# A change to a kernel

A Trainium2 kernel in raw Bass. Each change is traced through the code before it is run; then its result is given, and at the end why.

## The inputs

From the reference program:

~~~python
kernel_name = 'mk_early_fusion_d1_tok_img256_r4_0d6dc0'
~~~

The reference program's inputs, by name, type and shape:

~~~text
x: float32 [2, 64, 128, 64]
txt: float32 [2, 128, 64]
L0_tok_W: float32 [64, 1152]
L0_attn_W_qkv: float32 [64, 192]
L0_attn_b_qkv: float32 [192]
L0_attn_W_out: float32 [64, 64]
L0_attn_b_out: float32 [64]
L0_ffn_ln1_w: float32 [64]
L0_ffn_ln2_w: float32 [64]
L0_ffn_wq: float32 [64, 64]
L0_ffn_wk: float32 [32, 64]
L0_ffn_wv: float32 [32, 64]
L0_ffn_wo: float32 [64, 64]
L0_ffn_router_w: float32 [8, 64]
L0_ffn_w1: float32 [8, 170, 64]
L0_ffn_w2: float32 [8, 64, 170]
L0_ffn_w3: float32 [8, 170, 64]
~~~

## The kernel

This version passes the check below.

~~~python
from contextlib import ExitStack
import concourse.bass as bass
from concourse import mybir
F32 = mybir.dt.float32
F32R = mybir.dt.float32r
BF16 = mybir.dt.bfloat16
U32 = mybir.dt.uint32
ALU = mybir.AluOpType
ACT = mybir.ActivationFunctionType
AX = mybir.AxisListType
P = 128
B, C, T, V = 2, 64, 128, 64
PATCH, STRIDE = 16, 8
NBLK = T // STRIDE + 1
NPATCH = T // STRIDE
NF = 2 * (PATCH // 2 + 1)
RUN = 4
TOK = V * NPATCH
TXT = 128
L = TOK + TXT
TILES = L // P
GT = 3
GROUPS = TILES // GT
NG = B * GROUPS
NT = B * TILES
GW = GT * P
NH, NKV, HD = 4, 2, 16
NE, HID = 8, 170
NCH = NE * HID
PAIRS = NE // 2
CUT = (0, 114, 226, 340)
CHUNKS = PAIRS * 3
HIDP = 114
SCORE_ROWS = 66
WCOLS = 2 * NCH + NE
LN_SCALE = 2.0 ** 40
LN2_20 = 20 * 0.6931471805599453
NEG = -1e30
PRING = 4
def chunk(c):
    return (c // 3) * 2 * HID + CUT[c % 3], CUT[c % 3 + 1] - CUT[c % 3]
def s1_units(tile):
    n = (tile % TILES + 1) * P
    return [(h, k, min(512, n - k), k + 512 >= n) for k in range(0, n, 512) for h in range(NH)]
def s1_chunks(tile):
    return -(-(tile % TILES + 1) * P // 512)
def wave(groups, stages):
    return [(stages[k], groups[s - k]) for s in range(len(groups) + len(stages) - 1)
            for k in reversed(range(len(stages))) if 0 <= s - k < len(groups)]
def merged(main, side):
    order = [((i + 0.5) / len(main), 0, item) for i, item in enumerate(main)]
    order += [((i + 0.5) / len(side), 1, item) for i, item in enumerate(side)]
    return [item for _, _, item in sorted(order, key=lambda x: x[:2])]
def maxima_items(tiles):
    items, waiting = [], []
    for t in tiles:
        units = len(s1_units(t))
        for i in range(units):
            items.append(("max", t, i))
            if i == units // 2 and waiting:
                items.append(("max_row", waiting.pop()))
        waiting.append(t)
    return items + [("max_row", t) for t in waiting]
def attention_items(n, side):
    steps = GT * (n % GROUPS) + GT
    items = []
    for j in range(steps):
        items += [("score", n, j, h) for h in range(NH)]
        if j:
            items.append(("weigh", n, j - 1))
    items += [("weigh", n, steps - 1), ("y_copy", n), ("y_turn", n)]
    return merged(items, side)
def plan():
    g = [list(range(GROUPS * b, GROUPS * b + GROUPS)) for b in range(B)]
    stages_a = ["a_stats", "a_norm", "a_qkv", "a_sums", "a_kv"]
    stages_b = ["b_out", "b_norm", "b_turn", "b_qkv", "b_rope", "b_split", "b_qk"]
    stages_w = ["w_turn", "w_out", "w_norm", "w_split", "w_route"]
    tiles = [list(range(GT * n, GT * n + GT)) for n in range(NG)]
    order = [("tokens", 0)] + wave(g[0], stages_a) + [("kv", 0), ("tokens", 1)] + wave(g[0], stages_b)
    order += maxima_items(tiles[0])
    side = wave(g[1], stages_a) + [("kv", 1)] + wave(g[1], stages_b)
    first = attention_items(0, maxima_items(tiles[1])) + attention_items(1, maxima_items(tiles[2])) + attention_items(2, [])
    order += merged(first, side)
    order += maxima_items(tiles[3])
    order += attention_items(3, maxima_items(tiles[4])) + attention_items(4, maxima_items(tiles[5]))
    order += attention_items(5, wave(g[0], stages_w))
    return order + wave(g[1], stages_w)
def build(nc, x, txt, w_tok, qkv_w, qkv_b, w_vT, out_w, out_b, ln1, ln2, w_ffn, woT, routerT, w1T, w3T, w2T, dft, consts, out):
    with ExitStack() as ctx:
        def sb(name, shape, dt=F32):
            return ctx.enter_context(nc.sbuf_tensor(name, shape, dt))
        def sem(name):
            return ctx.enter_context(nc.semaphore(name))
        X = sb("X", [P, B, NBLK, RUN, V])
        early = sb("early", [P, 2 * NG * GW])
        Wt = early[0:NF, 0:C * C].rearrange("p (o c) -> p o c", c=C)
        xnT = early[0:C + 1, 0:NG * GW].rearrange("p (n q) -> p n q", n=NG)
        q2T = early[0:C, NG * GW:2 * NG * GW].rearrange("p (n q) -> p n q", n=NG)
        work = sb("work", [P, 16 * GT * C])
        WR = work[:, 0:WCOLS]
        cut = lambda first, k, pat, **kw: work[:, first * GT * C:(first + 2 * k) * GT * C].rearrange(pat, s=2, c=C, **kw)
        SQ = cut(0, 1, "p (s t c) -> p s t c", t=GT)
        QK2 = cut(2, 2, "p (s t a c) -> p s t a c", t=GT, a=2)
        Q4 = cut(6, 1, "p (s t c) -> p s t c", t=GT)
        KK = cut(8, 2, "p (s t a c) -> p s t a c", t=GT, a=2)
        Q2 = cut(12, 1, "p (s t c) -> p s t c", t=GT)
        HN = cut(14, 1, "p (s t c) -> p s t c", t=GT)
        WH = sb("WH", [P, WCOLS], F32R)
        WL = sb("WL", [P, WCOLS], F32R)
        W2 = sb("W2", [HIDP, CHUNKS, P])
        G = sb("G", [P, 2, RUN, 64])
        dft_sb = sb("dft_sb", [NF, PATCH])
        cst = sb("cst", [P, 128 + 2 * TILES * HD + NE])
        ident = cst[:, 0:128]
        cos = cst[:, 128:128 + TILES * HD].rearrange("p (t e) -> p t e", e=HD)
        sin = cst[:, 128 + TILES * HD:128 + 2 * TILES * HD].rearrange("p (t e) -> p t e", e=HD)
        iota = cst[:, 128 + 2 * TILES * HD:128 + 2 * TILES * HD + NE]
        identb = sb("identb", [P, P], BF16)
        maskb = sb("maskb", [P, P], BF16)
        bias = sb("bias", [P, 5])
        b_eps5, b_eps6, b_zero, b_20, b_eps11 = (bias[:, i:i + 1] for i in range(5))
        ln1_sb = sb("ln1_sb", [C, 1])
        ln2_sb = sb("ln2_sb", [P, 1])
        Wqkv = sb("Wqkv", [C + 1, 192])
        wmean = sb("wmean", [C + 1, 2])
        WvT = sb("WvT", [C, C + 1])
        Wout = sb("Wout", [C, C])
        bout = sb("bout", [C + 1, C])
        WVO = sb("WVO", [C + 1, C])
        KVS = sb("KVS", [C, B, C])
        KVST = sb("KVST", [C, B, C])
        KVO = sb("KVO", [C, B, C])
        Wffn = sb("Wffn", [C, P])
        WoT = sb("WoT", [C, C])
        st = sb("st", [P, NG, 64])
        kst = sb("kst", [C, B, 4])
        KVA = sb("KVA", [P, B, C + 1])
        BN = sb("BN", [P, NG, GT, 6])
        MV = sb("MV", [P, NG, GT, 2])
        H = sb("H", [P, NT, C])
        D = sb("D", [P, NT, C])
        V1 = sb("V1", [P, 2, GT, C + 1])
        feat = sb("feat", [P, 2, GW])
        hfm = feat[:, :, :].rearrange("p s q -> p (s q)")[:, 0:TOK // 2]
        hnT = feat[0:C, :, :]
        yT = feat[0:C, :, :]
        QKs = sb("QKs", [P, 2, GT, 6, HD])
        RT = sb("RT", [P, 2, 2, GT, 6, HD])
        HL = sb("HL", [P, 2, GT, 6, 4, HD], F32R)
        QT = sb("QT", [SCORE_ROWS, NH, NT * P], F32R)
        KT = sb("KT", [SCORE_ROWS, NKV, NT * P], F32R)
        VA = sb("VA", [P, NT, NKV, 32])
        MXC = sb("MXC", [P, NT, NH, 3])
        NM = sb("NM", [P, NT, NH])
        ML = sb("ML", [P, NT, NH, 2], F32R)
        Xf = X[:, :, :, :, :].rearrange("p b k r v -> p (b k r v)")
        PR = Xf[:, 0:PRING * NH * GW].rearrange("p (s h q) -> p s h q", s=PRING, h=NH)
        yo = PRING * NH * GW
        YS = Xf[:, yo:yo + 2 * GW].rearrange("p (s q) -> p s q", s=2)
        YN = Xf[:, yo + 2 * GW:yo + 2 * GW + NT * C].rearrange("p (t h e) -> p t h e", h=NH, e=HD)
        FL = sb("FL", [P, 2, GT, 2, C], F32R)
        FT = sb("FT", [P, NG, GW], F32R)
        RL = sb("RL", [P, NT, NE])
        TOP = sb("TOP", [P, NT, NE])
        IDX = sb("IDX", [P, NT, NE], U32)
        IDF = sb("IDF", [P, NT, 2])
        WA = sb("WA", [P, NT, NE])
        WB = sb("WB", [P, NT, NE])
        SI = Xf[0:HIDP, 0:3 * GW].rearrange("p (s q) -> p s q", s=3)
        HH = Xf[0:HIDP, 3 * GW:6 * GW].rearrange("p (s q) -> p s q", s=3)
        YW = Xf[:, 6 * GW:6 * GW + 3 * NE * C].rearrange("p (s e c) -> p s e c", s=3, e=NE)
        bank = [ctx.enter_context(nc.psum_tensor(f"bank{i}", [P, 512], F32)) for i in range(8)]
        names = """s_x0 s_x1 s_wtok s_cst s_wa s_wf s_w2 s_txt s_out
            g_ready g_done c_bf c_bias c_ones w_split w_small w_rows w2_zero wvo_ready wvo_done bout_zero
            tok_done h_fm h_tp h_copied a_var a_rstd a_xn a_tp a_xT a_qk a_v a_sqr a_vc a_r a_q4 a_kk a_n2 a_rq a_q2n
            a_kv a_kvs a_q2tp a_q2T p_c p_rc p_kvs p_tp p_kvT p_kvo p_kvoS
            b_o b_h1 b_var b_rstd b_rr b_hn b_h2 b_tp b_hT b_q b_qkc b_rt b_hl b_qt b_qT b_kT
            s_done s_max s_nm s_ml s_mt s_mT st_done e_done m_done pv_done y_cp y_tp y_n
            w_tp w_yT w_o w_h w_ss w_rs w_fl w_ft w_fT w_r w_lg w_e w_wt
            m_a m_b m_s m_h m_y m_yw m_tr
            ve_chain ac_chain po_chain""".split()
        z = {n: sem(n) for n in names}
        block = ctx.enter_context(nc.Block())
        order = plan()
        def follow(stages):
            for kind, *args in order:
                if kind in stages:
                    stages[kind](*args)
        def linker(eng, chain):
            count = [0]
            def link(ins):
                count[0] += 1
                ins.then_inc(chain, 1)
                eng.wait_ge(chain, count[0])
            return link
        def bc(ap, shape):
            return ap.unsqueeze(len(ap.shape)).to_broadcast(shape)
        def tiles(n):
            return slice(GT * n, GT * n + GT)
        @block.sync
        def _(sp):
            sp.dma_start(dft_sb[:, :], dft).then_inc(z["s_wtok"], 16)
            sp.dma_start(Wt[:, :, :], w_tok).then_inc(z["s_wtok"], 16)
            for b in range(B):
                xb = x[b].rearrange("c (k h r) v -> h c k r v", h=2, r=RUN)
                for h in range(2):
                    sp.dma_start(X[64 * h:64 * h + 64, b, 0:NBLK - 1, :, :], xb[h]).then_inc((z["s_x0"], z["s_x1"])[b], 16)
                last = x[b][:, T - 1:T, :]
                for h in range(2):
                    for r in range(RUN):
                        sp.dma_start(X[64 * h:64 * h + 64, b, NBLK - 1, r:r + 1, :], last).then_inc((z["s_x0"], z["s_x1"])[b], 16)
            for n in range(NG):
                b, g = divmod(n, GROUPS)
                sp.wait_ge(z["m_tr"], GT * n + GT)
                sp.dma_start(out[b, GW * g:GW * g + GW, :].rearrange("(t p) c -> p t c", p=P), H[:, tiles(n), :]).then_inc(z["s_out"], 16)
            sp.wait_ge(z["s_out"], 16 * NG)
        @block.gpsimd
        def _(po):
            link = linker(po, z["po_chain"])
            po.memset(bias[:, 0:1], 1e-5)
            po.memset(bias[:, 1:2], 1e-6)
            po.memset(bias[:, 2:3], 0.0)
            po.memset(bias[:, 4:5], 1e-11)
            po.memset(bias[:, 3:4], LN2_20).then_inc(z["c_bias"], 1)
            link(po.memset(identb[:, :], 0.0))
            link(po.memset(maskb[:, :], 0.0))
            po.affine_select(out=identb[:, :], in_=identb[:, :], compare_op=ALU.not_equal, fill=1.0, base=0,
                             pattern=[[-1, P]], channel_multiplier=1).then_inc(z["c_bf"], 1)
            po.affine_select(out=maskb[:, :], in_=maskb[:, :], compare_op=ALU.is_ge, fill=NEG, base=0,
                             pattern=[[-1, P]], channel_multiplier=1).then_inc(z["c_bf"], 1)
            po.memset(W2[:, :, :], 0.0).then_inc(z["w2_zero"], 1)
            po.memset(bout[:, :], 0.0).then_inc(z["bout_zero"], 1)
            link(po.memset(VA[:, :, :, :], 0.0))
            po.memset(VA[:, :, :, HD:HD + 1], 1.0)
            po.memset(V1[:, :, :, C:C + 1], 1.0).then_inc(z["c_ones"], 1)
            def a_sums(n):
                r = st[:, n, 21:27].rearrange("p (t two) -> p t two", two=2)
                q, k = QK2[:, n % 2, :, 0, :], QK2[:, n % 2, :, 1, :]
                po.wait_ge(z["a_sqr"], n + 1)
                po.tensor_tensor(Q4[:, n % 2, :, :], q, q, ALU.mult).then_inc(z["a_q4"], 1)
                po.wait_ge(z["a_r"], n + 1)
                if n >= 2:
                    po.wait_ge(z["a_kv"], n - 1)
                link(po.tensor_tensor(KK[:, n % 2, :, 0, :], k, bc(r[:, :, 1], [P, GT, C]), ALU.mult))
                po.tensor_tensor(KK[:, n % 2, :, 1, :], KK[:, n % 2, :, 0, :], KK[:, n % 2, :, 0, :], ALU.mult).then_inc(z["a_kk"], 1)
            def b_rope(n):
                g = n % GROUPS
                s = n % 2
                shape = [P, GT, 6, HD // 2]
                cb = cos[:, GT * g:GT * g + GT, :].unsqueeze(2).to_broadcast([P, GT, 6, HD])
                sn = sin[:, GT * g:GT * g + GT, :].unsqueeze(2)
                po.wait_ge(z["b_qkc"], 2 * n + 2)
                if n >= 2:
                    po.wait_ge(z["b_hl"], n - 1)
                po.tensor_tensor(RT[:, s, 0], QKs[:, s], cb, ALU.mult)
                po.tensor_tensor(RT[:, s, 1, :, :, 0:8], QKs[:, s, :, :, 8:16], sn[:, :, :, 0:8].to_broadcast(shape), ALU.mult)
                link(po.tensor_tensor(RT[:, s, 1, :, :, 8:16], QKs[:, s, :, :, 0:8], sn[:, :, :, 8:16].to_broadcast(shape), ALU.mult))
                po.tensor_tensor(RT[:, s, 0], RT[:, s, 0], RT[:, s, 1], ALU.add).then_inc(z["b_rt"], 1)
            def max_split(t, i):
                if i < len(s1_units(t)) - 1:
                    return
                po.wait_ge(z["s_nm"], t + 1)
                link(po.tensor_copy(ML[:, t, :, 0], NM[:, t, :]))
                po.tensor_tensor(ML[:, t, :, 1], NM[:, t, :], ML[:, t, :, 0], ALU.subtract).then_inc(z["s_ml"], 1)
            steps = [0]
            def causal(n, j, h):
                if h < NH - 1:
                    return
                steps[0] += 1
                if j >= GT * (n % GROUPS):
                    q0 = P * (j - GT * (n % GROUPS))
                    po.wait_ge(z["e_done"], NH * steps[0])
                    dia = PR[:, (steps[0] - 1) % PRING, :, q0:q0 + P]
                    po.affine_select(out=dia, in_=dia, compare_op=ALU.is_ge, fill=0.0, base=0,
                                     pattern=[[0, NH], [1, P]], channel_multiplier=-1).then_inc(z["m_done"], 1)
            def w_norm(n):
                po.wait_ge(z["w_ss"], n + 1)
                po.tensor_tensor(H[:, tiles(n), :], H[:, tiles(n), :], D[:, tiles(n), :], ALU.add).then_inc(z["w_h"], 1)
            follow({"a_sums": a_sums, "b_rope": b_rope, "max": max_split, "score": causal, "w_norm": w_norm})
            for n in range(NG):
                for r in range(GT):
                    t = GT * n + r
                    y = YW[:, t % 3]
                    po.wait_ge(z["m_yw"], t + 1)
                    link(po.tensor_tensor(y[:, 0:4, :], y[:, 0:4, :], y[:, 4:8, :], ALU.add))
                    link(po.tensor_tensor(y[:, 0:2, :], y[:, 0:2, :], y[:, 2:4, :], ALU.add))
                    link(po.tensor_tensor(y[:, 0, :], y[:, 0, :], y[:, 1, :], ALU.add))
                    ins = po.tensor_tensor(H[:, t, :], H[:, t, :], y[:, 0, :], ALU.add)
                    ins.then_inc(z["m_tr"], 1)
        @block.scalar
        def _(ac):
            link = linker(ac, z["ac_chain"])
            ac.dma_start(cst[:, :], consts).then_inc(z["s_cst"], 16)
            ac.dma_start(Wqkv[0:C, :], qkv_w).then_inc(z["s_wa"], 16)
            ac.dma_start(Wqkv[C:C + 1, :], qkv_b).then_inc(z["s_wa"], 16)
            ac.dma_start(WvT[:, :], w_vT).then_inc(z["s_wa"], 16)
            ac.dma_start(Wout[:, :], out_w).then_inc(z["s_wa"], 16)
            ac.dma_start(Wffn[:, :], w_ffn).then_inc(z["s_wa"], 16)
            ac.dma_start(WoT[:, :], woT).then_inc(z["s_wa"], 16)
            ac.dma_start(ln1_sb[:, :], ln1).then_inc(z["s_wa"], 16)
            ac.wait_ge(z["bout_zero"], 1)
            ac.dma_start(bout[C:C + 1, :], out_b).then_inc(z["s_wa"], 16)
            for b in range(B):
                ac.dma_start(H[:, TILES * (b + 1) - 1, :], txt[b]).then_inc(z["s_txt"], 16)
            for h in range(2):
                rows = slice(64 * h, 64 * h + 64)
                ac.dma_start(ln2_sb[rows, :], ln2).then_inc(z["s_wf"], 16)
                ac.dma_start(WR[rows, 0:NCH], w1T).then_inc(z["s_wf"], 16)
                ac.dma_start(WR[rows, NCH:2 * NCH], w3T).then_inc(z["s_wf"], 16)
                ac.dma_start(WR[rows, 2 * NCH:WCOLS], routerT).then_inc(z["s_wf"], 16)
            ac.wait_ge(z["w2_zero"], 1)
            w2v = w2T.rearrange("(q two) h c -> two h q c", two=2)
            W2v = W2[:, :, :].rearrange("h (q k) c -> h k q c", k=3)
            a, m = CUT[1], HID - CUT[1]
            ac.dma_start(W2v[0:a, 0, :, 0:C], w2v[0, 0:a]).then_inc(z["s_w2"], 16)
            ac.dma_start(W2v[0:m, 1, :, 0:C], w2v[0, a:HID]).then_inc(z["s_w2"], 16)
            ac.dma_start(W2v[m:2 * m, 1, :, C:P], w2v[1, 0:m]).then_inc(z["s_w2"], 16)
            ac.dma_start(W2v[0:a, 2, :, C:P], w2v[1, m:HID]).then_inc(z["s_w2"], 16)
            ac.wait_ge(z["c_bias"], 1)
            ac.preload_act_table_set("natural_log_exp_and_others")
            def rsqrt(dst, src, tmp, scale, eps):
                link(ac.activation(tmp, src, ACT.Ln, bias=eps, scale=scale))
                return ac.activation(dst, tmp, ACT.Exp, bias=b_zero, scale=-0.5)
            def rsqrt_tiny(dst, src, tmp, rows=P):
                link(ac.activation(tmp, src, ACT.Ln, bias=b_zero[0:rows], scale=LN_SCALE))
                return ac.activation(dst, tmp, ACT.Exp, bias=b_20[0:rows], scale=-0.5)
            def tokens(b):
                ac.wait_ge(z["tok_done"], b + 1)
                for half in range(2):
                    rows = slice(C * half, C * half + C)
                    ac.activation(hfm[rows, :].rearrange("p (v k) -> p v k", k=NPATCH),
                                  bank[6][rows, :].rearrange("p (k v) -> p v k", k=NPATCH), ACT.Copy).then_inc(z["h_fm"], 1)
                ac.wait_ge(z["h_tp"], b + 1)
                ac.activation(H[:, TILES * b:TILES * b + 8, :].rearrange("p (h t) c -> p h t c", h=2),
                              bank[7][:, :].rearrange("p (t h c) -> p h t c", t=4, h=2), ACT.Copy).then_inc(z["h_copied"], 1)
            def a_stats(n):
                ac.wait_ge(z["a_var"], n + 1)
                rsqrt(st[:, n, 12:15], MV[:, n, :, 1], st[:, n, 9:12], 1.0, b_eps5).then_inc(z["a_rstd"], 1)
            def a_norm(n):
                ac.wait_ge(z["a_tp"], n + 1)
                ac.activation(xnT[0:C, n, :], bank[6][0:C, 0:GW], ACT.Copy).then_inc(z["a_xT"], 1)
            def a_qkv(n):
                if n == 0:
                    ac.wait_ge(z["c_ones"], 1)
                    ac.wait_ge(z["w_split"], 1)
                if n >= 2:
                    ac.wait_ge(z["a_q2n"], n - 1)
                    ac.wait_ge(z["a_kv"], n - 1)
                ac.wait_ge(z["a_qk"], n + 1)
                ac.activation(QK2[:, n % 2, :, :, :].rearrange("p t a c -> p (t a c)"), bank[7][:, 0:GT * P], ACT.Square).then_inc(z["a_sqr"], 1)
                ac.wait_ge(z["a_v"], n + 1)
                ac.activation(V1[:, n % 2, :, 0:C], bank[6][:, 0:GT * C].rearrange("p (t c) -> p t c", c=C), ACT.Copy).then_inc(z["a_vc"], 1)
            def a_sums(n):
                ac.wait_ge(z["a_n2"], n + 1)
                rsqrt_tiny(st[:, n, 33:36], st[:, n, 27:30], st[:, n, 30:33]).then_inc(z["a_rq"], 1)
            def a_kv(n):
                ac.wait_ge(z["a_q2tp"], n + 1)
                ac.activation(q2T[:, n, :], bank[6][0:C, 0:GW], ACT.Copy).then_inc(z["a_q2T"], 1)
            def kv(b):
                ac.wait_ge(z["p_c"], b + 1)
                rsqrt_tiny(kst[:, b, 2:3], kst[:, b, 0:1], kst[:, b, 1:2], C).then_inc(z["p_rc"], 1)
            def b_out(n):
                ac.wait_ge(z["b_var"], n + 1)
                rsqrt(st[:, n, 18:21], MV[:, n, :, 1], st[:, n, 15:18], 1 + 1e-6, b_eps11).then_inc(z["b_rr"], 1)
                rsqrt(st[:, n, 12:15], MV[:, n, :, 1], st[:, n, 9:12], 1.0, b_eps5).then_inc(z["b_rstd"], 1)
            def b_turn(n):
                ac.wait_ge(z["b_tp"], n + 1)
                ac.activation(hnT[:, n % 2, :], bank[6][0:C, 0:GW], ACT.Copy).then_inc(z["b_hT"], 1)
            def b_qkv(n):
                ac.wait_ge(z["b_q"], n + 1)
                if n >= 2:
                    ac.wait_ge(z["b_rt"], n - 1)
                q = bank[7][:, 0:GT * P].rearrange("p (t c) -> p t c", c=P)
                ac.activation(QKs[:, n % 2, :, :, :].rearrange("p t h e -> p t (h e)"), q[:, :, 0:96], ACT.Copy).then_inc(z["b_qkc"], 1)
                ac.activation(VA[:, tiles(n), :, 0:HD], q[:, :, 96:128].rearrange("p t (v e) -> p t v e", e=HD), ACT.Copy).then_inc(z["b_qkc"], 1)
            def b_qk(n):
                for t in range(GT * n, GT * n + GT):
                    ac.wait_ge(z["b_qt"], t + 1)
                    ac.activation(QT[0:64, :, t * P:t * P + P], bank[6][0:64, :].rearrange("p (h q) -> p h q", h=NH), ACT.Copy).then_inc(z["b_qT"], 1)
            units = [0]
            def score(n, j, h):
                q0 = max(0, P * (j - GT * (n % GROUPS)))
                u = units[0]
                units[0] += 1
                step = u // NH
                if step >= PRING and h == 0:
                    ac.wait_ge(z["pv_done"], step - PRING + 1)
                ac.wait_ge(z["st_done"], u + 1)
                ac.activation(PR[:, step % PRING, h, q0:GW], bank[2 + u % 3][:, q0:GW], ACT.Exp,
                              bias=b_zero, scale=HD ** -0.5).then_inc(z["e_done"], 1)
            def y_copy(n):
                ac.wait_ge(z["pv_done"], units[0] // NH)
                if n >= 2:
                    ac.wait_ge(z["y_tp"], n - 1)
                ac.activation(YS[:, n % 2, :], bank[5][:, 0:GW], ACT.Copy).then_inc(z["y_cp"], 1)
            def w_turn(n):
                ac.wait_ge(z["w_tp"], n + 1)
                ac.activation(yT[:, n % 2, :], bank[6][0:C, 0:GW], ACT.Copy).then_inc(z["w_yT"], 1)
            def w_out(n):
                ac.wait_ge(z["w_ss"], n + 1)
                rsqrt(st[:, n, 33:36], st[:, n, 27:30], st[:, n, 30:33], 1 / C, b_eps6).then_inc(z["w_rs"], 1)
            def w_split(n):
                ac.wait_ge(z["w_ft"], n + 1)
                ac.activation(FT[:, n, :], bank[6][:, 0:GW], ACT.Copy).then_inc(z["w_fT"], 1)
            def w_route(n):
                ac.wait_ge(z["w_lg"], n + 1)
                ac.activation(RL[:, tiles(n), :], RL[:, tiles(n), :], ACT.Exp, bias=b_zero).then_inc(z["w_e"], 1)
            follow({"tokens": tokens, "a_stats": a_stats, "a_norm": a_norm, "a_qkv": a_qkv, "a_sums": a_sums, "a_kv": a_kv,
                    "kv": kv, "b_out": b_out, "b_turn": b_turn, "b_qkv": b_qkv, "b_qk": b_qk, "score": score,
                    "y_copy": y_copy, "w_turn": w_turn, "w_out": w_out, "w_split": w_split, "w_route": w_route})
            u = 0
            for n in range(NG):
                for c in range(CHUNKS):
                    m = chunk(c)[1]
                    ac.wait_ge(z["m_a"], u + 1)
                    if u >= 3:
                        ac.wait_ge(z["m_h"], u - 2)
                    ac.activation(SI[0:m, u % 3, :], bank[u % 2][0:m, 0:GW], ACT.Silu, bias=b_zero[0:m]).then_inc(z["m_s"], 1)
                    u += 1
        @block.vector
        def _(ve):
            link = linker(ve, z["ve_chain"])
            ve.wait_ge(z["g_ready"], 1)
            for h in range(2):
                for a in range(2):
                    src = bank[2 + a][64 * h:64 * h + 64, :].rearrange("p (o j h r) -> p h j r o", o=32, j=2, h=2)[:, h]
                    ins = ve.tensor_copy(G[64 * h:64 * h + 64, :, :, 32 * a:32 * a + 32], src)
            ins.then_inc(z["g_done"], 1)
            ve.memset(xnT[C:C + 1, :, :], 1.0)
            ve.wait_ge(z["s_wa"], 16 * 8)
            qk = Wqkv[:, 0:P].rearrange("p (a c) -> p a c", a=2)
            link(ve.tensor_reduce(wmean[:, :], qk, AX.X, ALU.add))
            link(ve.tensor_scalar(wmean[:, :], wmean[:, :], -1 / C, None, ALU.mult))
            ve.tensor_tensor(qk, qk, bc(wmean[:, :], [C + 1, 2, C]), ALU.add)
            ve.tensor_scalar(Wffn[:, :], Wffn[:, :], ln1_sb[:, 0:1], None, ALU.mult).then_inc(z["w_small"], 1)
            ve.wait_ge(z["wvo_ready"], 1)
            ve.tensor_tensor(WVO[:, :], bank[6][0:C + 1, P:P + C], bout[:, :], ALU.add).then_inc(z["wvo_done"], 1)
            ve.wait_ge(z["s_wf"], 16 * 8)
            link(ve.tensor_scalar(WR[:, :], WR[:, :], ln2_sb[:, 0:1], None, ALU.mult))
            link(ve.tensor_copy(WH[:, :], WR[:, :]))
            ve.tensor_tensor(WL[:, :], WR[:, :], WH[:, :], ALU.subtract).then_inc(z["w_split"], 1)
            def stats(n, done):
                for r in range(GT):
                    ins = ve.bn_stats(BN[:, n, r, :], H[:, GT * n + r, :])
                link(ins)
                for r in range(GT):
                    ins = ve.bn_aggr(MV[:, n, r, :], BN[:, n, r, :])
                ins.then_inc(done, 1)
            def normalised(n, dst, rstd, done):
                for r in range(GT):
                    ins = ve.tensor_scalar(dst(r), H[:, GT * n + r, :], MV[:, n, r, 0:1], st[:, n, rstd + r:rstd + r + 1], ALU.subtract, ALU.mult)
                ins.then_inc(done, 1)
            def a_stats(n):
                ve.wait_ge(z["h_copied"], n // GROUPS + 1)
                if n % GROUPS == GROUPS - 1:
                    ve.wait_ge(z["s_txt"], 16 * B)
                stats(n, z["a_var"])
            def a_norm(n):
                ve.wait_ge(z["a_rstd"], n + 1)
                normalised(n, lambda r: D[:, GT * n + r, :], 12, z["a_xn"])
            def a_sums(n):
                r = st[:, n, 21:27]
                ve.wait_ge(z["a_sqr"], n + 1)
                link(ve.tensor_reduce(st[:, n, 15:21], QK2[:, n % 2, :, :, :].rearrange("p t a c -> p (t a) c"), AX.X, ALU.add))
                link(ve.tensor_scalar(r, st[:, n, 15:21], 1e-7, None, ALU.add))
                ve.reciprocal(r, r).then_inc(z["a_r"], 1)
                ve.wait_ge(z["a_r"], n + 1)
                rq = r.rearrange("p (t two) -> p t two", two=2)[:, :, 0]
                ve.wait_ge(z["a_q4"], n + 1)
                link(ve.tensor_reduce(st[:, n, 27:30], Q4[:, n % 2, :, :], AX.X, ALU.add))
                link(ve.tensor_tensor(st[:, n, 27:30], st[:, n, 27:30], rq, ALU.mult))
                link(ve.tensor_tensor(st[:, n, 27:30], st[:, n, 27:30], rq, ALU.mult))
                ve.tensor_scalar(st[:, n, 27:30], st[:, n, 27:30], 1e-24, None, ALU.max).then_inc(z["a_n2"], 1)
            def a_kv(n):
                b, g = divmod(n, GROUPS)
                rq = st[:, n, 21:27].rearrange("p (t two) -> p t two", two=2)[:, :, 0]
                ve.wait_ge(z["a_rq"], n + 1)
                link(ve.tensor_tensor(st[:, n, 36:39], st[:, n, 33:36], rq, ALU.mult))
                if n >= 2:
                    ve.wait_ge(z["a_q2tp"], n - 1)
                for r in range(GT):
                    ins = ve.tensor_scalar(Q2[:, n % 2, r, :], QK2[:, n % 2, r, 0, :], st[:, n, 36 + r:37 + r], None, ALU.mult)
                ins.then_inc(z["a_q2n"], 1)
                ve.wait_ge(z["a_kv"], n + 1)
                if g == 0:
                    ins = ve.tensor_copy(KVA[:, b, :], bank[7][:, 0:C + 1])
                else:
                    ve.wait_ge(z["a_kvs"], n)
                    ins = ve.tensor_tensor(KVA[:, b, :], KVA[:, b, :], bank[7][:, 0:C + 1], ALU.add)
                ins.then_inc(z["a_kvs"], 1)
            def kv(b):
                ve.wait_ge(z["a_kvs"], GROUPS * (b + 1))
                ve.tensor_scalar(kst[:, b, 0:1], KVA[C:P, b, C:C + 1], 1e-24, None, ALU.max).then_inc(z["p_c"], 1)
                ve.wait_ge(z["p_rc"], b + 1)
                ve.tensor_scalar(KVS[:, b, :], KVA[0:C, b, 0:C], kst[:, b, 2:3], L ** -0.5, ALU.mult, ALU.mult).then_inc(z["p_kvs"], 1)
                ve.wait_ge(z["p_tp"], b + 1)
                ve.tensor_copy(KVST[:, b, :], bank[6][0:C, 0:C]).then_inc(z["p_kvT"], 1)
                ve.wait_ge(z["p_kvo"], b + 1)
                ve.tensor_copy(KVO[:, b, :], bank[7][0:C, 0:C]).then_inc(z["p_kvoS"], 1)
                if b == 0:
                    ve.memset(QT[64:66, :, :].bitcast(F32), 0.0)
                    ve.memset(KT[64:66, :, :].bitcast(F32), 1.0).then_inc(z["w_rows"], 1)
            def b_out(n):
                ve.wait_ge(z["b_o"], n + 1)
                ve.tensor_tensor(H[:, tiles(n), :], H[:, tiles(n), :], bank[7][:, 0:GT * C].rearrange("p (t c) -> p t c", c=C), ALU.add).then_inc(z["b_h1"], 1)
                ve.wait_ge(z["b_h1"], n + 1)
                stats(n, z["b_var"])
            def b_norm(n):
                ve.wait_ge(z["b_rr"], n + 1)
                if n >= 2:
                    ve.wait_ge(z["b_tp"], n - 1)
                normalised(n, lambda r: HN[:, n % 2, r, :], 18, z["b_hn"])
                ve.wait_ge(z["b_rstd"], n + 1)
                normalised(n, lambda r: D[:, GT * n + r, :], 12, z["b_h2"])
            def b_split(n):
                s = n % 2
                ve.wait_ge(z["b_rt"], n + 1)
                if n >= 2:
                    ve.wait_ge(z["b_qt"], GT * (n - 1))
                link(ve.tensor_copy(HL[:, s, :, :, 0, :], RT[:, s, 0]))
                link(ve.tensor_tensor(HL[:, s, :, :, 1, :], RT[:, s, 0], HL[:, s, :, :, 0, :], ALU.subtract))
                for slot in range(2):
                    ve.tensor_copy(HL[:, s, :, 0:NH, 2 + slot, :], HL[:, s, :, 0:NH, 1 - slot, :])
                ve.tensor_copy(HL[:, s, :, NH:6, 2:4, :].rearrange("p t h a e -> p t h (a e)"),
                               HL[:, s, :, NH:6, 0:2, :].rearrange("p t h a e -> p t h (a e)")).then_inc(z["b_hl"], 1)
            def b_qk(n):
                for t in range(GT * n, GT * n + GT):
                    ve.wait_ge(z["b_qt"], t + 1)
                    ve.tensor_copy(KT[0:64, :, t * P:t * P + P], bank[7][0:64, 0:NKV * P].rearrange("p (h q) -> p h q", h=NKV)).then_inc(z["b_kT"], 1)
            unit = [0]
            def row_max(t, i):
                h, k, w, _ = s1_units(t)[i]
                u = unit[0]
                unit[0] += 1
                ve.wait_ge(z["s_done"], u + 1)
                ve.tensor_reduce(MXC[:, t, h, k // 512:k // 512 + 1], bank[u % 2][:, 0:w], AX.X, ALU.max, negate=True).then_inc(z["s_max"], 1)
                if i == len(s1_units(t)) - 1:
                    ve.wait_ge(z["s_max"], unit[0])
                    ve.tensor_reduce(NM[:, t, :], MXC[:, t, :, 0:s1_chunks(t)], AX.X, ALU.min).then_inc(z["s_nm"], 1)
            def max_row(t):
                ve.wait_ge(z["s_mt"], t + 1)
                ve.tensor_copy(QT[64:66, :, t * P:t * P + P], bank[6][0:2, :].rearrange("p (h q) -> p h q", h=NH)).then_inc(z["s_mT"], 1)
            def y_turn(n):
                ve.wait_ge(z["y_tp"], n + 1)
                y = bank[7][:, 0:GT * P].rearrange("p (t h e) -> p t h e", t=GT, h=NH)
                rs = st[:, n, 40:52].rearrange("p (t h) -> p t h", t=GT)
                link(ve.reciprocal(rs, y[:, :, :, HD]))
                ve.tensor_tensor(YN[:, tiles(n), :, :], y[:, :, :, 0:HD], bc(rs, [P, GT, NH, HD]), ALU.mult).then_inc(z["y_n"], 1)
            def w_out(n):
                ve.wait_ge(z["w_o"], n + 1)
                link(ve.tensor_tensor(D[:, tiles(n), :], D[:, tiles(n), :], bank[7][:, 0:GT * C].rearrange("p (t c) -> p t c", c=C), ALU.add))
                for r in range(GT):
                    x2 = D[:, GT * n + r, :]
                    ins = ve.tensor_tensor_reduce(SQ[:, n % 2, r, :], x2, x2, 1.0, 0.0, ALU.mult, ALU.add, st[:, n, 27 + r:28 + r])
                ins.then_inc(z["w_ss"], 1)
            def w_norm(n):
                ve.wait_ge(z["w_rs"], n + 1)
                ve.wait_ge(z["w_h"], n + 1)
                for r in range(GT):
                    x2 = D[:, GT * n + r, :]
                    ins = ve.tensor_scalar(x2, x2, st[:, n, 33 + r:34 + r], None, ALU.mult)
                link(ins)
                if n >= 2:
                    ve.wait_ge(z["w_ft"], n - 1)
                link(ve.tensor_copy(FL[:, n % 2, :, 0, :], D[:, tiles(n), :]))
                ve.tensor_tensor(FL[:, n % 2, :, 1, :], D[:, tiles(n), :], FL[:, n % 2, :, 0, :], ALU.subtract).then_inc(z["w_fl"], 1)
            def w_route(n):
                t3 = tiles(n)
                ve.wait_ge(z["w_r"], n + 1)
                lg = bank[7][:, 0:GT * NE].rearrange("p (t e) -> p t e", e=NE)
                link(ve.tensor_reduce(st[:, n, 52:55], lg, AX.X, ALU.max, negate=True))
                ve.tensor_tensor(RL[:, t3, :], lg, bc(st[:, n, 52:55], [P, GT, NE]), ALU.add).then_inc(z["w_lg"], 1)
                ve.wait_ge(z["w_e"], n + 1)
                ve.tensor_reduce(st[:, n, 55:58], RL[:, t3, :], AX.X, ALU.add)
                for t in range(GT * n, GT * n + GT):
                    ins = ve.max(TOP[:, t, :], RL[:, t, :])
                link(ins)
                for t in range(GT * n, GT * n + GT):
                    ins = ve.max_index(IDX[:, t, :], TOP[:, t, :], RL[:, t, :])
                link(ins)
                ve.tensor_copy(IDF[:, t3, :], IDX[:, t3, 0:2])
                link(ve.tensor_tensor(st[:, n, 58:61], TOP[:, t3, 0], TOP[:, t3, 1], ALU.add))
                link(ve.scalar_tensor_tensor(out=st[:, n, 58:61], in0=st[:, n, 55:58], scalar=1e-9, in1=st[:, n, 58:61],
                                             op0=ALU.mult, op1=ALU.add))
                link(ve.reciprocal(st[:, n, 58:61], st[:, n, 58:61]))
                for t in range(GT * n, GT * n + GT):
                    ve.tensor_scalar(WA[:, t, :], iota, IDF[:, t, 0:1], TOP[:, t, 0:1], ALU.is_equal, ALU.mult)
                    ins = ve.tensor_scalar(WB[:, t, :], iota, IDF[:, t, 1:2], TOP[:, t, 1:2], ALU.is_equal, ALU.mult)
                link(ins)
                link(ve.tensor_tensor(WA[:, t3, :], WA[:, t3, :], WB[:, t3, :], ALU.add))
                ve.tensor_tensor(WA[:, t3, :], WA[:, t3, :], bc(st[:, n, 58:61], [P, GT, NE]), ALU.mult).then_inc(z["w_wt"], 1)
            follow({"a_stats": a_stats, "a_norm": a_norm, "a_sums": a_sums, "a_kv": a_kv, "kv": kv, "b_out": b_out, "b_norm": b_norm,
                    "b_split": b_split, "b_qk": b_qk, "max": row_max, "max_row": max_row, "y_turn": y_turn,
                    "w_out": w_out, "w_norm": w_norm, "w_route": w_route})
            ve.wait_ge(z["w_wt"], NG)
            u = 0
            for n in range(NG):
                for c in range(CHUNKS):
                    m = chunk(c)[1]
                    ve.wait_ge(z["m_s"], u + 1)
                    ve.wait_ge(z["m_b"], u + 1)
                    if u >= 3:
                        ve.wait_ge(z["m_y"], u - 2)
                    ve.tensor_tensor(HH[0:m, u % 3, :], SI[0:m, u % 3, :], bank[2 + u % 2][0:m, 0:GW], ALU.mult).then_inc(z["m_h"], 1)
                    u += 1
                for r in range(GT):
                    t = GT * n + r
                    ve.wait_ge(z["m_y"], CHUNKS * (n + 1))
                    if t >= 3:
                        ve.wait_ge(z["m_tr"], t - 2)
                    ve.tensor_tensor(YW[:, t % 3], bank[4 + r][:, :].rearrange("p (e c) -> p e c", c=C), bc(WA[:, t, :], [P, NE, C]), ALU.mult).then_inc(z["m_yw"], 1)
        @block.tensor
        def _(pe):
            pe.wait_ge(z["s_wtok"], 32)
            for o in range(C):
                for h in range(2):
                    ins = pe.matmul(bank[2 + o // 32][64 * h:64 * h + 64, (o % 32) * PATCH:(o % 32 + 1) * PATCH], Wt[:, o, :], dft_sb[:, :],
                                    start=True, stop=True, tile_position=(0, 64 * h))
            ins.then_inc(z["g_ready"], 1)
            pe.wait_ge(z["s_wa"], 16 * 8)
            pe.matmul(bank[6][0:C + 1, P:P + C], WvT[:, :], Wout[:, :], start=True, stop=True).then_inc(z["wvo_ready"], 1)
            pe.wait_ge(z["wvo_done"], 1)
            pe.wait_ge(z["s_cst"], 16)
            pe.wait_ge(z["g_done"], 1)
            reader = {}
            def take(i, read, count):
                if i in reader:
                    pe.wait_ge(*reader[i])
                reader[i] = (z[read], count)
                return bank[i]
            def tokens(b):
                pe.wait_ge((z["s_x0"], z["s_x1"])[b], 16 * (2 + 2 * RUN))
                dst = take(6, "h_fm", 2 * b + 2)
                taps = [(j, q) for j in range(2) for q in range(RUN)]
                for i, (j, q) in enumerate(taps):
                    for half in range(2):
                        xs = X[:, b, j:j + NPATCH, q, V // 2 * half:V // 2 * half + V // 2]
                        ins = pe.matmul(dst[C * half:C * half + C, :], G[:, j, q, :], xs, start=(i == 0), stop=(i == 2 * RUN - 1),
                                        tile_position=(0, C * half))
                ins.then_inc(z["tok_done"], 1)
                pe.wait_ge(z["h_fm"], 2 * b + 2)
                dst = take(7, "h_copied", b + 1)
                for t in range(4):
                    ins = pe.transpose(dst[:, P * t:P * t + P], hfm[:, P * t:P * t + P], ident)
                ins.then_inc(z["h_tp"], 1)
            def turn(dst, src, done):
                for r in range(GT):
                    ins = pe.transpose(dst[0:C, P * r:P * r + P], src(r), ident)
                ins.then_inc(z[done], 1)
            def a_norm(n):
                pe.wait_ge(z["a_xn"], n + 1)
                turn(take(6, "a_xT", n + 1), lambda r: D[:, GT * n + r, :], "a_tp")
            def a_qkv(n):
                if n == 0:
                    pe.wait_ge(z["w_small"], 1)
                pe.wait_ge(z["a_xT"], n + 1)
                dst = take(7, "a_sqr", n + 1)
                for r in range(GT):
                    ins = pe.matmul(dst[:, P * r:P * r + P], xnT[:, n, P * r:P * r + P], Wqkv[:, 0:P], start=True, stop=True)
                ins.then_inc(z["a_qk"], 1)
                dst = take(6, "a_vc", n + 1)
                for r in range(GT):
                    ins = pe.matmul(dst[:, C * r:C * r + C], xnT[:, n, P * r:P * r + P], Wqkv[:, P:192], start=True, stop=True)
                ins.then_inc(z["a_v"], 1)
            def a_kv(n):
                pe.wait_ge(z["a_kk"], n + 1)
                pe.wait_ge(z["a_vc"], n + 1)
                dst = take(7, "a_kvs", n + 1)
                for r in range(GT):
                    kk = KK[:, n % 2, r, :, :].rearrange("p a c -> p (a c)")
                    ins = pe.matmul(dst[:, 0:C + 1], kk, V1[:, n % 2, r, :], start=(r == 0), stop=(r == GT - 1))
                ins.then_inc(z["a_kv"], 1)
                pe.wait_ge(z["a_q2n"], n + 1)
                turn(take(6, "a_q2T", n + 1), lambda r: Q2[:, n % 2, r, :], "a_q2tp")
            def kv(b):
                pe.wait_ge(z["p_kvs"], b + 1)
                pe.transpose(take(6, "p_kvT", b + 1)[0:C, 0:C], KVS[:, b, :], ident[0:C, 0:C]).then_inc(z["p_tp"], 1)
                pe.wait_ge(z["p_kvT"], b + 1)
                pe.matmul(take(7, "p_kvoS", b + 1)[0:C, 0:C], KVST[:, b, :], Wout[:, :], start=True, stop=True).then_inc(z["p_kvo"], 1)
            def b_out(n):
                pe.wait_ge(z["p_kvoS"], n // GROUPS + 1)
                pe.wait_ge(z["a_q2T"], n + 1)
                dst = take(7, "b_h1", n + 1)
                for r in range(GT):
                    o = dst[:, C * r:C * r + C]
                    pe.matmul(o, xnT[:, n, P * r:P * r + P], WVO[:, :], start=True, stop=False)
                    ins = pe.matmul(o, q2T[:, n, P * r:P * r + P], KVO[:, n // GROUPS, :], start=False, stop=True)
                ins.then_inc(z["b_o"], 1)
            def b_turn(n):
                pe.wait_ge(z["b_hn"], n + 1)
                turn(take(6, "b_hT", n + 1), lambda r: HN[:, n % 2, r, :], "b_tp")
            def b_qkv(n):
                pe.wait_ge(z["b_hT"], n + 1)
                dst = take(7, "b_qkc", 2 * n + 2)
                for r in range(GT):
                    ins = pe.matmul(dst[:, P * r:P * r + P], hnT[:, n % 2, P * r:P * r + P], Wffn[:, :], start=True, stop=True)
                ins.then_inc(z["b_q"], 1)
            def b_qk(n):
                pe.wait_ge(z["b_hl"], n + 1)
                for t in range(GT * n, GT * n + GT):
                    src = HL[:, n % 2, t % GT].bitcast(F32).rearrange("p h a e -> p h (a e)")
                    dst = take(6, "b_qT", t + 1)
                    for h in range(NH):
                        pe.transpose(dst[0:64, P * h:P * h + P], src[:, h], ident)
                    dst = take(7, "b_kT", t + 1)
                    for h in range(NKV):
                        ins = pe.transpose(dst[0:64, P * h:P * h + P], src[:, NH + h], ident)
                    ins.then_inc(z["b_qt"], 1)
            unit = [0]
            def row_max(t, i):
                b = t // TILES
                h, k, w, diag = s1_units(t)[i]
                u = unit[0]
                unit[0] += 1
                if u == 0:
                    pe.wait_ge(z["c_bf"], 2)
                    pe.wait_ge(z["w_rows"], 1)
                if i == 0:
                    pe.wait_ge(z["b_qT"], t + 1)
                    pe.wait_ge(z["b_kT"], t + 1)
                if u >= 2:
                    pe.wait_ge(z["s_max"], u - 1)
                o = bank[u % 2]
                k0 = b * L + k
                ins = pe.matmul(o[:, 0:w], QT[:, h, t * P:t * P + P], KT[:, h // 2, k0:k0 + w], start=True, stop=not diag)
                if diag:
                    ins = pe.matmul(o[:, w - P:w], identb[:, :], maskb[:, :], start=False, stop=True)
                ins.then_inc(z["s_done"], 1)
            def max_row(t):
                pe.wait_ge(z["s_ml"], t + 1)
                dst = take(6, "s_mT", t + 1)
                for h in range(NH):
                    ins = pe.transpose(dst[0:2, P * h:P * h + P], ML[:, t, h, :].bitcast(F32), ident)
                ins.then_inc(z["s_mt"], 1)
            units = [0]
            steps = [0]
            diagonals = [0]
            def score(n, j, h):
                g = n % GROUPS
                q0 = max(0, P * (j - GT * g))
                key = (n // GROUPS) * L + P * j
                u = units[0]
                units[0] += 1
                if j == 0 and h == 0:
                    pe.wait_ge(z["s_mT"], GT * n + GT)
                if u >= 3:
                    pe.wait_ge(z["e_done"], u - 2)
                pe.matmul(bank[2 + u % 3][:, q0:GW], KT[:, h // 2, key:key + P], QT[:, h, GW * n + q0:GW * n + GW],
                          start=True, stop=True).then_inc(z["st_done"], 1)
            def weigh(n, j):
                g = n % GROUPS
                q0 = max(0, P * (j - GT * g))
                i = steps[0]
                steps[0] += 1
                if j == 0 and n:
                    pe.wait_ge(z["y_cp"], n)
                pe.wait_ge(z["e_done"], NH * (i + 1))
                if j >= GT * g:
                    diagonals[0] += 1
                    pe.wait_ge(z["m_done"], diagonals[0])
                for h in range(NH):
                    ins = pe.matmul(bank[5][32 * h:32 * h + 32, q0:GW], VA[:, (n // GROUPS) * TILES + j, h // 2, :],
                                    PR[:, i % PRING, h, q0:GW], start=(j == 0), stop=(j == GT * g + GT - 1), tile_position=(0, 32 * h))
                ins.then_inc(z["pv_done"], 1)
            def y_turn(n):
                pe.wait_ge(z["y_cp"], n + 1)
                dst = take(7, "y_n", n + 1)
                for r in range(GT):
                    ins = pe.transpose(dst[:, P * r:P * r + P], YS[:, n % 2, P * r:P * r + P], ident)
                ins.then_inc(z["y_tp"], 1)
            def w_turn(n):
                pe.wait_ge(z["y_n"], n + 1)
                turn(take(6, "w_yT", n + 1), lambda r: YN[:, GT * n + r, :, :].rearrange("p h e -> p (h e)"), "w_tp")
            def w_out(n):
                pe.wait_ge(z["w_yT"], n + 1)
                dst = take(7, "w_ss", n + 1)
                for r in range(GT):
                    ins = pe.matmul(dst[:, C * r:C * r + C], yT[:, n % 2, P * r:P * r + P], WoT[:, :], start=True, stop=True)
                ins.then_inc(z["w_o"], 1)
            def w_split(n):
                pe.wait_ge(z["w_fl"], n + 1)
                dst = take(6, "w_fT", n + 1)
                for r in range(GT):
                    src = FL[:, n % 2, r, :, :].bitcast(F32).rearrange("p a c -> p (a c)")
                    ins = pe.transpose(dst[:, P * r:P * r + P], src, ident)
                ins.then_inc(z["w_ft"], 1)
            def w_route(n):
                if n == 0:
                    pe.wait_ge(z["w_split"], 1)
                pe.wait_ge(z["w_fT"], n + 1)
                dst = take(7, "w_lg", n + 1)
                for r in range(GT):
                    for w, first in ((WH, True), (WL, False)):
                        ins = pe.matmul(dst[:, NE * r:NE * r + NE], FT[:, n, P * r:P * r + P], w[:, 2 * NCH:WCOLS], start=first, stop=not first)
                ins.then_inc(z["w_r"], 1)
            follow({"tokens": tokens, "a_norm": a_norm, "a_qkv": a_qkv, "a_kv": a_kv, "kv": kv, "b_out": b_out, "b_turn": b_turn,
                    "b_qkv": b_qkv, "b_qk": b_qk, "max": row_max, "max_row": max_row, "score": score, "weigh": weigh, "y_turn": y_turn,
                    "w_turn": w_turn, "w_out": w_out, "w_split": w_split, "w_route": w_route})
            pe.wait_ge(z["s_w2"], 64)
            pe.wait_ge(z["w_lg"], NG)
            def hidden(n, c, u):
                c0, m = chunk(c)
                for k, (base, dst, sem_) in enumerate(((0, bank[u % 2], z["m_a"]), (NCH, bank[2 + u % 2], z["m_b"]))):
                    if u >= 2:
                        pe.wait_ge((z["m_s"], z["m_h"])[k], u - 1)
                    for w, first in ((WH, True), (WL, False)):
                        ins = pe.matmul(dst[0:m, 0:GW], w[:, base + c0:base + c0 + m], FT[:, n, :], start=first, stop=not first)
                    ins.then_inc(sem_, 1)
            def combine(n, c, u):
                m = chunk(c)[1]
                pair, k = divmod(c, 3)
                lo, hi = ((0, C), (0, P), (C, P))[k]
                pe.wait_ge(z["m_h"], u + 1)
                if c == 0 and n:
                    pe.wait_ge(z["m_yw"], GT * n)
                for r in range(GT):
                    ins = pe.matmul(bank[4 + r][:, P * pair + lo:P * pair + hi], HH[0:m, u % 3, P * r:P * r + P], W2[0:m, c, lo:hi],
                                    start=(c == 0), stop=(c == CHUNKS - 1), skip_group_check=True)
                ins.then_inc(z["m_y"], 1)
            todo = [(n, c, CHUNKS * n + c) for n in range(NG) for c in range(CHUNKS)]
            for i, item in enumerate(todo):
                hidden(*item)
                if i:
                    combine(*todo[i - 1])
            combine(*todo[-1])
def kernel(x, txt, L0_tok_W, L0_attn_W_qkv, L0_attn_b_qkv, L0_attn_W_out, L0_attn_b_out, L0_ffn_ln1_w, L0_ffn_ln2_w,
           L0_ffn_wq, L0_ffn_wk, L0_ffn_wv, L0_ffn_wo, L0_ffn_router_w, L0_ffn_w1, L0_ffn_w2, L0_ffn_w3):
    import numpy as np
    import concourse.bacc as bacc
    from concourse.bass_utils import run_bass_kernel_spmd
    c = np.ascontiguousarray
    f = np.arange(PATCH // 2 + 1)[:, None] * np.arange(PATCH)[None, :] * (2 * np.pi / PATCH)
    dft = np.concatenate([np.cos(f), -np.sin(f)]) / np.sqrt(PATCH)
    inv = 1.0 / 10000.0 ** (np.arange(0, HD, 2, dtype=np.float32) / HD)
    angle = np.outer(np.arange(L, dtype=np.float32), inv)
    table = lambda a, b: np.concatenate([a, b], axis=1).reshape(TILES, P, HD).transpose(1, 0, 2).reshape(P, TILES * HD)
    consts = np.concatenate([np.eye(P), table(np.cos(angle), np.cos(angle)), table(-np.sin(angle), np.sin(angle)),
                             np.tile(np.arange(NE), (P, 1))], axis=1)
    flatT = lambda w: c(w.reshape(NCH, C).T)
    arrays = {
        "x": c(x), "txt": c(txt),
        "w_tok": c(L0_tok_W.reshape(C, NF, C).transpose(1, 0, 2)),
        "qkv_w": c(L0_attn_W_qkv), "qkv_b": c(L0_attn_b_qkv.reshape(1, 3 * C)),
        "w_vT": c(np.concatenate([L0_attn_W_qkv[:, 2 * C:], L0_attn_b_qkv[None, 2 * C:]]).T),
        "out_w": c(L0_attn_W_out), "out_b": c(L0_attn_b_out.reshape(1, C)),
        "ln1": c(L0_ffn_ln1_w.reshape(C, 1)), "ln2": c(L0_ffn_ln2_w.reshape(C, 1)),
        "w_ffn": c(np.concatenate([L0_ffn_wq, L0_ffn_wk, L0_ffn_wv]).T),
        "woT": c(L0_ffn_wo.T), "routerT": c(L0_ffn_router_w.T),
        "w1T": flatT(L0_ffn_w1), "w3T": flatT(L0_ffn_w3), "w2T": c(L0_ffn_w2.transpose(0, 2, 1)),
        "dft": dft.astype(np.float32), "consts": consts.astype(np.float32),
    }
    nc = bacc.Bacc("TRN2", target_bir_lowering=False, num_devices=1)
    args = {n: nc.dram_tensor(f"in_{n}", a.shape, F32, kind="ExternalInput").ap() for n, a in arrays.items()}
    out = nc.dram_tensor("out_h", [B, L, C], F32, kind="ExternalOutput").ap()
    build(nc, out=out, **args)
    r = run_bass_kernel_spmd(nc, [{f"in_{n}": a for n, a in arrays.items()}], core_ids=[0])
    return r.results[0]["out_h"]
~~~

## The check

Each version is built for the chip and then run in the instruction-level simulator with its race detector on. The run must end, and the outputs must be finite and agree with the reference within bounds. A version can fail by a data race, a semaphore race, a deadlock, NaN or inf, wrong values, a read of memory that it has not written, or a refusal by the build. The simulator fills memory that was never written with NaN and refuses most reads of bytes that still belong to an earlier tile.

## Change 1, to the kernel above

~~~diff
--- before.py
+++ after.py
@@ -31,7 +31,6 @@
 CUT = (0, 114, 226, 340)
 CHUNKS = PAIRS * 3
 HIDP = 114
-SCORE_ROWS = 66
 WCOLS = 2 * NCH + NE
 LN_SCALE = 2.0 ** 40
 LN2_20 = 20 * 0.6931471805599453
@@ -147,8 +146,8 @@
         QKs = sb("QKs", [P, 2, GT, 6, HD])
         RT = sb("RT", [P, 2, 2, GT, 6, HD])
         HL = sb("HL", [P, 2, GT, 6, 4, HD], F32R)
-        QT = sb("QT", [SCORE_ROWS, NH, NT * P], F32R)
-        KT = sb("KT", [SCORE_ROWS, NKV, NT * P], F32R)
+        QT = sb("QT", [P, NH, NT * P], F32R)
+        KT = sb("KT", [P, NKV, NT * P], F32R)
         VA = sb("VA", [P, NT, NKV, 32])
         MXC = sb("MXC", [P, NT, NH, 3])
         NM = sb("NM", [P, NT, NH])
@@ -229,10 +228,17 @@
             po.affine_select(out=maskb[:, :], in_=maskb[:, :], compare_op=ALU.is_ge, fill=NEG, base=0,
                              pattern=[[-1, P]], channel_multiplier=1).then_inc(z["c_bf"], 1)
             po.memset(W2[:, :, :], 0.0).then_inc(z["w2_zero"], 1)
+            po.wait_ge(z["w2_zero"], 1)
             po.memset(bout[:, :], 0.0).then_inc(z["bout_zero"], 1)
+            po.wait_ge(z["bout_zero"], 1)
             link(po.memset(VA[:, :, :, :], 0.0))
             po.memset(VA[:, :, :, HD:HD + 1], 1.0)
             po.memset(V1[:, :, :, C:C + 1], 1.0).then_inc(z["c_ones"], 1)
+            po.wait_ge(z["c_ones"], 1)
+            link(po.memset(QT[64:P, :, :].bitcast(F32), 0.0))
+            link(po.memset(KT[64:P, :, :].bitcast(F32), 0.0))
+            po.memset(KT[64:66, :, :].bitcast(F32), 1.0).then_inc(z["w_rows"], 1)
+            po.wait_ge(z["w_rows"], 1)
             def a_sums(n):
                 r = st[:, n, 21:27].rearrange("p (t two) -> p t two", two=2)
                 q, k = QK2[:, n % 2, :, 0, :], QK2[:, n % 2, :, 1, :]
@@ -497,9 +503,6 @@
                 ve.tensor_copy(KVST[:, b, :], bank[6][0:C, 0:C]).then_inc(z["p_kvT"], 1)
                 ve.wait_ge(z["p_kvo"], b + 1)
                 ve.tensor_copy(KVO[:, b, :], bank[7][0:C, 0:C]).then_inc(z["p_kvoS"], 1)
-                if b == 0:
-                    ve.memset(QT[64:66, :, :].bitcast(F32), 0.0)
-                    ve.memset(KT[64:66, :, :].bitcast(F32), 1.0).then_inc(z["w_rows"], 1)
             def b_out(n):
                 ve.wait_ge(z["b_o"], n + 1)
                 ve.tensor_tensor(H[:, tiles(n), :], H[:, tiles(n), :], bank[7][:, 0:GT * C].rearrange("p (t c) -> p t c", c=C), ALU.add).then_inc(z["b_h1"], 1)
~~~

### Trace

1. The hunks, in order.
 - Hunk 1 removes the constant `SCORE_ROWS = 66`.
 - Hunk 2 gives `QT` and `KT` P = 128 rows instead of 66.
 - Hunk 3 adds Pool waits on `w2_zero`, `bout_zero` and `c_ones`. It also adds Pool memsets of `QT[64:P]` (0.0), `KT[64:P]` (0.0) and `KT[64:66]` (1.0). The last of these increments `w_rows`, and Pool then waits on it.
 - Hunk 4 removes the two Vector memsets in `kv(0)`, one of which incremented `w_rows`.

2. Constants: T=128 and STRIDE=8 give NPATCH=16, TOK=1024, L=1152, TILES=9, GROUPS=3, NG=6, NT=18, GW=384. `SCORE_ROWS` was used only in the two `sb(...)` lines, and both now use `P`. No stale name remains.

3. Does space grow? `QT` takes 4*2304*4 = 36864 bytes per partition and `KT` takes 2*2304*4 = 18432. Only the row count changes, and an SBUF tensor with fewer than 128 rows already reserved its bytes on all 128 partitions. The total is therefore unchanged.

4. Which reads widen? `row_max` uses `QT[:, h, t*P:t*P+P]` and `KT[:, h // 2, k0:k0 + w]`, and `score` uses both with full rows. The contraction goes from 66 to 128, which is the array's height. The free sizes are unchanged: w ≤ 512, and GW-q0 ≤ 384. A 128-row F32R operand is already used in `hidden`, where `FT` and `WH` each have 128 partitions. The operands are legal.

5. Who writes the 128 rows?
 - Rows 0..63 come from `b_qk`: Scalar `QT[0:64, ...]` and Vector `KT[0:64, ...]`.
 - Rows 64..127 of `QT` come from the memset over all 4 heads and all 2304 columns.
 - Rows 64..127 of `KT` come from the zero memset, also over the full free range.
 - Rows 64..65 of `KT` are overwritten with 1.0.

 Rows 66..127 contribute 0*0 = 0, with no NaN fill left in either operand. The first `row_max` sees 0*1 on rows 64..65, as before. After `max_row`, `score` sees the negated maximum in two parts times 1.0. The sums keep their value.

6. Can the ones in `KT[64:66]` be overtaken by the zeros? Both writes are on Pool. `link(po.memset(KT[64:P, ...], 0.0))` increments `po_chain` on completion and waits for it before the next memset issues. The Trainium skill's GPSIMD page says that the Q7 cores do not synchronise across consecutive Pool instructions, and that a wait on the completion semaphore is the remedy. That wait stands here. The order holds.

7. Does `w_rows` cover all three memsets? The linked `QT` memset is awaited first, then the linked `KT` zero memset, then the ones memset issues and increments `w_rows` to 1. PE executes `pe.wait_ge(z["w_rows"], 1)` at u == 0, before the first matmul that reads either tensor. In `plan()` the maxima of `tiles[0]` precede every score, so no `score` runs on PE ahead of that wait. Each group's `score` also follows its own `s_mT` wait.

8. Suspicion: `max_row` on Vector writes `QT[64:66, :, t*P:t*P+P]`. That used to follow a memset on the same engine, and now follows one on Pool. Is it ordered?
 - For t=0, Vector waits for `s_mt >= 1`.
 - That increment comes from PE transposes issued after PE passed `w_rows >= 1`, and they themselves wait for `s_ml`.
 - So Pool's `QT` memset → Pool's wait → `w_rows` → PE → `s_mt` → Vector is a full chain.
 - For t=9 and t=17 the same chain holds, being later on PE.

 The write of the real row cannot be wiped by the zeros.

9. Do the early memsets clash with `b_qk`? Pool touches partitions 64..127, while Scalar and Vector touch 0..63, so the partitions are disjoint. `QT` and `KT` are their own tensors and are not carved from `early`, `work` or `X`. No aliased bytes are written.

10. The removed Vector block held no waits. It did, through `w_rows`, tell PE that Vector's `kv(0)` had finished. Did anything lean on that?
 - The `KVO` copy has its own `p_kvoS`, which PE awaits in `b_out`.
 - Banks 0 and 1 are first used by `row_max`.
 - The next reuse of banks 6 and 7 after `kv(0)` goes through `take`, which waits for the last reader.
 - Score's banks 2..4 follow `g_done`, which PE awaited before `tokens`.

 Nothing else depended on it.

11. The semaphores, counted. `w_rows` is incremented once (Pool) and awaited at 1 by PE and Pool. `w2_zero`, `bout_zero` and `c_ones` each have one increment and waits at 1, now with two waiters; none is cleared. `po_chain` gains two link counts at the point where `count[0]` advances by two, and the later links in `a_sums`, `b_rope` and `max_split` number onward from there. Each link waits at once, so no two increments are in flight together.

12. Can the new Pool waits deadlock? Each awaits the increment of the Pool instruction just issued, and those memsets wait on no other engine. Scalar's `bout_zero`, `w2_zero`, `c_bias` and `c_ones` needs are all met by Pool's preamble, and `c_ones` is incremented before the new `QT`/`KT` work. The first `a_sums` on Pool only starts later. There is no cycle.

13. Operand rules for the added memsets: the target is SBUF, which Pool may write. They are 4-byte F32 views starting at partition 64 with 64 or 2 partitions, using the same `.bitcast(F32)` form that the removed Vector memsets used on the same tensors. Pool already issues F32 memsets on 3-D tensors, such as `W2`.

14. Neighbours: `po.memset(VA[..HD:HD+1], 1.0)` has no increment of its own. It stands before V1's memset and touches neither `QT` nor `KT`. The linked `VA` zeroing comes before `c_ones`, which Scalar awaits before it writes `VA`. That arrangement is untouched by the diff.

15. Weighing: no fault was found. The riskiest new access is the Pool zeroing of `QT[64:P]` against Vector's later write of `QT[64:66]`. It is closed by the link wait, by `pe.wait_ge(z["w_rows"], 1)` and by `ve.wait_ge(z["s_mt"], t + 1)`. The small remaining doubt is an unseen builder rule on wider F32R operands. The version is expected to pass.

Verdict before the run: it passes the check (chance of passing: 95 in 100).

### Result

The version passed the check.

## Why change 1 passed

A near version failed with a data race:

~~~text
RaceCondition: Serialization hazard (Pool instruction with Q7 core 4 writing SBUF partitions 64-79 then Pool instruction with Q7 core 0 writing SBUF partitions 64-79): the earlier instruction is Pool instruction #15 and engine Pool is only synchronized with Pool instructions through #11 when the current instruction issues; two Q7 cores both reading, or both writing, the same 16 SBUF partitions at the same time can corrupt data and hang the Pool engine (seen on trn2 hardware). Make the Pool engine wait for the earlier instruction's completion before it issues the current one.
Earlier instruction:
[cut]
~~~

From that version to this one:

~~~diff
--- before.py
+++ after.py
@@ -229,11 +229,15 @@
                              pattern=[[-1, P]], channel_multiplier=1).then_inc(z["c_bf"], 1)
             po.memset(W2[:, :, :], 0.0).then_inc(z["w2_zero"], 1)
-            po.memset(QT[64:P, :, :].bitcast(F32), 0.0)
-            link(po.memset(KT[64:P, :, :].bitcast(F32), 0.0))
-            po.memset(KT[64:66, :, :].bitcast(F32), 1.0).then_inc(z["w_rows"], 1)
+            po.wait_ge(z["w2_zero"], 1)
             po.memset(bout[:, :], 0.0).then_inc(z["bout_zero"], 1)
+            po.wait_ge(z["bout_zero"], 1)
             link(po.memset(VA[:, :, :, :], 0.0))
             po.memset(VA[:, :, :, HD:HD + 1], 1.0)
             po.memset(V1[:, :, :, C:C + 1], 1.0).then_inc(z["c_ones"], 1)
+            po.wait_ge(z["c_ones"], 1)
+            link(po.memset(QT[64:P, :, :].bitcast(F32), 0.0))
+            link(po.memset(KT[64:P, :, :].bitcast(F32), 0.0))
+            po.memset(KT[64:66, :, :].bitcast(F32), 1.0).then_inc(z["w_rows"], 1)
+            po.wait_ge(z["w_rows"], 1)
             def a_sums(n):
                 r = st[:, n, 21:27].rearrange("p (t two) -> p t two", two=2)
~~~

The risky point is Pool's own queue. In Pool compute instructions the Q7 cores are counted from the operand's start partition (a settled fact, matching the message). `po.memset(QT[64:P, ...])` starts at 64, so core 0 writes partitions 64-79. The earlier preamble memsets start at 0, so core 4 has those partitions in `W2` (114 rows), `VA` and `V1`. The message and the GPSIMD page agree that program order on Pool does not order different cores; a completion wait does.

In the near version the `QT` memset stood directly after `W2`, with no wait. The message reports core 4 then core 0 on 64-79. It does not name the pair; likely these two.

Here the line directly before the `QT` memset, `po.wait_ge(z["c_ones"], 1)`, closes it. The `V1` memset completes only when all eight cores finish, and each core takes its shares in order, so the unincremented `VA[..., HD:HD + 1]` memset is covered too. `po.wait_ge(z["w_rows"], 1)` guards the other side: later Pool work, such as `a_sums`, starts at 0 again. For this hazard the added `w2_zero` and `bout_zero` waits look redundant, since those neighbours share start 0 (not run). Before the change, no Pool instruction there started at 64; Vector wrote rows 64 and 65, and rows 66-127 did not exist.

On a chip. No chip run of this version is shown, and a pass in the simulator leaves that open.

The trace in hindsight. The forecast was right, but no step found the reason these waits exist. Step 6 came nearest: it states that consecutive Pool instructions leave the cores unsynchronised, yet applies it only to the two `KT` memsets. Step 12 tests the new waits only for deadlock, and step 14 clears the neighbour because it "touches neither `QT` nor `KT`"; that is true, but the hazard is over partitions 64-79, whatever the tensor.

Step 15 is false: "The riskiest new access is the Pool zeroing of `QT[64:P]` against Vector's later write". The near version failed on Pool against Pool, core 4 then core 0.

The pass settles its doubt about "wider F32R operands" for build and simulator.

To carry over. When a memset starting at partition 64 joins Pool instructions starting at partition 0, map Q7 cores from each operand's start, and check for a Pool completion wait before and after it, even when the tensors differ.
